# A change to a kernel

A Trainium2 kernel in raw Bass. Each change is traced through the code before it is run; then its result is given, and at the end why.

## The inputs

From the reference program:

~~~python
kernel_name = 'mk_early_fusion_d4_tok_img256_r4_1fc1f6'
~~~

The reference program's inputs, by name, type and shape:

~~~text
x: float32 [8, 3, 96, 96]
txt: float32 [8, 128, 64]
L0_tok_W: float32 [64, 768]
L0_tok_b: float32 [64]
L0_attn_in_proj_w: float32 [256, 64]
L0_attn_in_proj_b: float32 [256]
L0_attn_conv_w: float32 [128, 4]
L0_attn_conv_b: float32 [128]
L0_attn_x_proj_w: float32 [48, 128]
L0_attn_dt_proj_w: float32 [128, 16]
L0_attn_dt_proj_b: float32 [128]
L0_attn_A_log: float32 [128, 16]
L0_attn_D_ssm: float32 [128]
L0_attn_out_proj_w: float32 [64, 128]
L0_attn_out_proj_b: float32 [64]
L0_attn_ln1_g: float32 [64]
L0_attn_ln1_b: float32 [64]
L0_attn_fc1_w: float32 [256, 64]
L0_attn_fc1_b: float32 [256]
L0_attn_fc2_w: float32 [64, 256]
L0_attn_fc2_b: float32 [64]
L0_attn_ln2_g: float32 [64]
L0_attn_ln2_b: float32 [64]
L0_ffn_W1: float32 [64, 256]
L0_ffn_b1: float32 [256]
L0_ffn_Wg: float32 [256, 8]
L0_ffn_bg: float32 [8]
L0_ffn_Wd: float32 [8, 256, 64]
L0_ffn_bd: float32 [8, 64]
L1_attn_Wks: float32 [8, 64, 32]
L1_attn_Wqs: float32 [8, 64, 32]
L1_attn_Wvs: float32 [8, 64, 64]
L1_attn_Wo: float32 [8, 64, 64]
L1_ffn_hl_w: float32 [4, 16, 64]
L1_ffn_hl_b: float32 [4, 16]
L1_ffn_wq: float32 [4, 4, 16, 16]
L1_ffn_wk: float32 [4, 16, 16]
L1_ffn_wv: float32 [4, 16, 16]
L1_ffn_gate_w: float32 [4, 4, 64]
L1_ffn_gate_b: float32 [4, 4]
L1_ffn_ln_g: float32 [16]
L1_ffn_ln_b: float32 [16]
L1_ffn_fc1_w: float32 [16, 16]
L1_ffn_fc1_b: float32 [16]
L1_ffn_fc2_w: float32 [16, 16]
L1_ffn_fc2_b: float32 [16]
L1_ffn_fnorm_g: float32 [16]
L1_ffn_fnorm_b: float32 [16]
L1_ffn_fgate_w: float32 [4, 64]
L2_attn_w_qkv: float32 [1536, 64]
L2_attn_w_out: float32 [64, 512]
L2_attn_b_out: float32 [64]
L2_ffn_ln1_w: float32 [64]
L2_ffn_ln2_w: float32 [64]
L2_ffn_wq: float32 [64, 64]
L2_ffn_wk: float32 [32, 64]
L2_ffn_wv: float32 [32, 64]
L2_ffn_wo: float32 [64, 64]
L2_ffn_router_w: float32 [8, 64]
L2_ffn_w1: float32 [8, 170, 64]
L2_ffn_w2: float32 [8, 64, 170]
L2_ffn_w3: float32 [8, 170, 64]
L3_attn_Wq: float32 [64, 512]
L3_attn_bq: float32 [512]
L3_attn_Wk: float32 [64, 512]
L3_attn_bk: float32 [512]
L3_attn_Wv: float32 [64, 512]
L3_attn_bv: float32 [512]
L3_attn_Wo: float32 [512, 64]
L3_attn_bo: float32 [64]
L3_ffn_gamma: float32 [64]
L3_ffn_beta: float32 [64]
L3_ffn_Wr: float32 [64, 8]
L3_ffn_br: float32 [8]
L3_ffn_W1: float32 [8, 64, 128]
L3_ffn_b1: float32 [8, 128]
L3_ffn_W2: float32 [8, 128, 64]
L3_ffn_b2: float32 [8, 64]
~~~

## The kernel

This version passes the check below. Parts that the changes do not touch are left out, as marked.

~~~python
import math
from contextlib import ExitStack
import numpy as np
import concourse.bass as bass
from concourse import mybir
F32 = mybir.dt.float32
BF16 = mybir.dt.bfloat16
I32 = mybir.dt.int32
U32 = mybir.dt.uint32
ALU = mybir.AluOpType
ACT = mybir.ActivationFunctionType
X = mybir.AxisListType.X
# ... lines 13 to 17 left out
SEQ = N_IMG + N_TXT
TP = SEQ // 2
D = 64
G = 2
U = 2 * G
COLS = G * SEQ
GROUPS = 2
# ... lines 25 to 27 left out
DI, NST, DTR, DCONV = 128, 16, 16, 4
HID2 = 8 * 170
CHUNKS2 = [min(128, HID2 - at) for at in range(0, HID2, 128)]
# ... lines 31 to 33 left out
class Steps:
    def __init__(self, sem):
        self.sem, self.n = sem, 0
    def did(self, ins):
        ins.then_inc(self.sem, 1)
        self.n += 1
    def wait(self, eng):
        eng.wait_ge(self.sem, self.n)
# ... lines 42 to 47 left out
def allocate(nc, ctx, w):
    def sb(name, shape, dt=F32):
        return ctx.enter_context(nc.sbuf_tensor(name, shape, dt))
    w.banks = ctx.enter_context(nc.psum_tensor("banks", [128, 8, BANK], F32))
# ... lines 52 to 54 left out
    w.xT = sb("xT", [128, GROUPS, COLS])
    w.xn = sb("xn", [TP, NT, D])
    w.resid = sb("resid", [TP, 2, 4, 16])
    w.in_first = sb("in_first", [TP, 2, 4, 16], U32)
    w.ident = sb("ident", [128, 128])
# ... lines 60 to 108 left out
    w.a2_Wq = sb("a2_Wq", [128, 4, D])
    w.a2_kT = sb("a2_kT", [128, 8, D])
    w.a2_vT = sb("a2_vT", [128, 8, D])
# ... lines 112 to 124 stand in the diff
    w.a3_Wk = sb("a3_Wk", [128, 8, D])
    w.a3_Wvo = sb("a3_Wvo", [128, 8, D])
    w.a3_bo = sb("a3_bo", [1, D])
    w.f3_g = sb("f3_g", [D, 1])
    w.f3_b = sb("f3_b", [D, 1])
    w.f3_Wr = sb("f3_Wr", [128, 8])
# ... lines 131 to 134 left out
def load_weights(nc, d, w, loaded_p):
    with ExitStack() as ctx:
        def sb(name, shape, dt=F32):
            return ctx.enter_context(nc.sbuf_tensor(name, shape, dt))
        sems = []
        def sem(name):
            sems.append(ctx.enter_context(nc.semaphore(name)))
            return sems[-1]
# ... lines 143 to 164 left out
        n_wo2 = sb("n_wo2", [D, 512])
        n_q2, n_k2 = sb("n_q2", [128, 2, D]), sb("n_k2", [128, 2, D])
# ... lines 167 to 174 stand in the diff
        n_sel_bc = sb("n_sel_bc", [96, 2 * NST, 128])
        n_maskQ = sb("n_maskQ", [128, TP])
# ... lines 177 to 181 left out
        turned, copied_v, copied_a = sem("turned"), sem("copied_v"), sem("copied_a")
        vo_done, decay_exp, centred = sem("vo_done"), sem("decay_exp"), sem("centred")
        cleared = sem("cleared")
        image_in, tok_in, tok_turned, tok_copied, tok_ps, feat_ready, img_turned, img_ready = map(
            sem, ("image_in", "tok_in", "tok_turned", "tok_copied", "tok_ps", "feat_ready", "img_turned", "img_ready"))
        bias_split = sem("bias_split")
        turns = [(n_in[:, c, :], w.inT[0:D, c * 128:(c + 1) * 128]) for c in range(2)]
        turns += [(n_xp[:, :], None)]
        XP = len(turns) - 1
        turns += [(n_dt[:, :], w.dtT[:, :]), (n_out[:, :], w.outT[:, :])]
        turns += [(n_fc1[:, c, :], w.fc1T[0:D, c * 128:(c + 1) * 128]) for c in range(2)]
        turns += [(n_fc2[:, c * 128:(c + 1) * 128], w.fc2T[:, c, :]) for c in range(2)]
        turns += [(n_Wv1[:, 2 * c:2 * c + 2, :].rearrange("p a b -> p (a b)"), a1_WvT[:, c, :]) for c in range(4)]
        turns += [(n_hl[:, :], w.f1_hlT[0:D, :])]
        turns += [(n_fg[:, :], w.f1_fgT[0:D, :])]
        for c in range(4):
            turns += [(n_kv[:, c, :], w.a2_kT[0:D, 2 * c:2 * c + 2, :].rearrange("p a b -> p (a b)")),
                      (n_kv[:, 4 + c, :], w.a2_vT[0:D, 2 * c:2 * c + 2, :].rearrange("p a b -> p (a b)")),
                      (n_wo2[:, c * 128:(c + 1) * 128], w.a2_woT[:, c, :])]
        turns += [(n_v2[:, :], w.f2_vT[0:D, :]), (n_o2[:, :], w.f2_oT[0:D, :]), (n_r2[:, :], w.f2_routerT[0:D, :])]
# ... lines 202 to 208 stand in the diff
        turns += [(n_q[:, n * D:(n + 1) * D], w.f1_qT[0:D, n, :]) for n in range(4)]
        turns += [(n_k[:, n * D:(n + 1) * D], w.f1_kT[0:D, n, :]) for n in range(4)]
        turns += [(n_v[:, :], w.f1_vT[0:D, :]), (n_f1[:, :], w.f1_fc1T[0:D, :]), (n_f2[:, :], w.f1_fc2T[0:D, :])]
        turns += [(n_gate[:, c * 128:(c + 1) * 128], w.f1_gateT[:, c, :]) for c in range(2)]
        turns += [(n_q2[:, c, :], w.f2_qkT[0:D, c, 0, :]) for c in range(2)]
        turns += [(n_k2[:, c, :], w.f2_qkT[0:D, c, 1, :]) for c in range(2)]
        fours = [turns[i:i + 4] for i in range(0, len(turns), 4)]
        assert XP < 4
        def slot(i, j, rows, cols):
            return w.psum[i % 6][0:rows, j * 128:j * 128 + cols]
        block = ctx.enter_context(nc.Block())
        row = lambda ap: ap.rearrange("(a n) -> a n", a=1)
        col = lambda ap: ap.rearrange("(n a) -> n a", a=1)
# ... lines 222 to 226 left out
        to_turn = [
# ... lines 228 to 245 left out
        direct = [
# ... lines 247 to 261 left out
            (n_bias[:, 0, :], row(d["L0_ffn_bd"].rearrange("e n -> (e n)")).broadcast_to([3, 8 * D])),
            (w.a1_Wk[0:D, :, :], d["L1_attn_Wks"].rearrange("h p k -> p h k")),
            (w.a1_Wq[0:D, :, :], d["L1_attn_Wqs"].rearrange("h p k -> p h k")),
            (a1_Wo[:, :, :], d["L1_attn_Wo"].rearrange("(c a) p k -> (a p) c k", a=2)),
            (w.f1_hlT[D:D + 1, :], d["L1_ffn_hl_b"].rearrange("(a n) o -> a (n o)", a=1)),
# ... lines 267 to 273 stand in the diff
            (w.a3_Wk[D:D + 1, :, :], row(d["L3_attn_bk"]).rearrange("a (h k) -> a h k", h=8)),
            (a3_Wo[:, :, :], d["L3_attn_Wo"].rearrange("(c p) k -> p c k", p=128)),
            (w.a3_bo[:, :], row(d["L3_attn_bo"])),
            (w.f3_g[:, :], col(d["L3_ffn_gamma"])),
            (w.f3_b[:, :], col(d["L3_ffn_beta"])),
            (w.f3_Wr[0:D, :], d["L3_ffn_Wr"]),
            (w.f3_Wr[D:D + 1, :], row(d["L3_ffn_br"])),
# ... lines 281 to 283 left out
            (n_bias[:, 1, :], row(d["L3_ffn_b2"].rearrange("e n -> (e n)")).broadcast_to([3, 8 * D])),
# ... lines 285 to 291 left out
        for a, n, k in ((w.m_ln1_g, "L0_attn_ln1_g", D), (w.m_ln1_b, "L0_attn_ln1_b", D),
                        (w.m_ln2_g, "L0_attn_ln2_g", D), (w.m_ln2_b, "L0_attn_ln2_b", D),
                        (w.f1_ln_g, "L1_ffn_ln_g", 16), (w.f1_ln_b, "L1_ffn_ln_b", 16),
# ... lines 295 to 304 stand in the diff
            direct.append((w.f1_fc1T[D:D + 1, 16 * n:16 * n + 16], row(d["L1_ffn_fc1_b"])))
            direct.append((w.f1_fc2T[D:D + 1, 16 * n:16 * n + 16], row(d["L1_ffn_fc2_b"])))
# ... lines 307 to 317 left out
        for n in range(4):
            at = slice(16 * n, 16 * n + 16)
            sparse += [(n_v[at, at], d["L1_ffn_wv"][n]), (n_f1[at, at], d["L1_ffn_fc1_w"]),
                       (n_f2[at, at], d["L1_ffn_fc2_w"]),
                       (n_gate[4 * n:4 * n + 4, 64 * n:64 * n + 64], d["L1_ffn_gate_w"][n])]
# ... lines 323 to 329 stand in the diff
        def all_loaded(eng):
            eng.wait_ge(to_turn_in, 16 * len(to_turn))
# ... lines 332 to 364 left out
        def _(pe):
# ... lines 366 to 376 left out
            last.then_inc(tok_ps, 1)
# ... lines 378 to 385 left out
            pe.wait_ge(to_turn_in, 16 * len(to_turn))
            for i, four in enumerate(fours):
# ... lines 388 to 394 left out
                last.then_inc(turned, 1)
# ... lines 396 to 398 left out
            for i, (vT, wo) in enumerate(((a1_WvT, a1_Wo), (a3_WvT, a3_Wo))):
                rows = vT.shape[2]
# ... lines 401 to 406 left out
        def _(dve):
# ... lines 408 to 413 left out
            dve.wait_ge(tok_ps, 1)
# ... lines 415 to 419 left out
            for i in range(0, len(fours), 2):
                dve.wait_ge(turned, i + 1)
# ... lines 422 to 432 left out
            for i, t in enumerate((w.a2_kT[0:D], w.a2_vT[0:D])):
                dve.tensor_reduce(mean_k[:, i, :], t[:, :, :], X, ALU.add).then_inc(centred, 1)
            for i, t in enumerate((w.a2_kT[0:D], w.a2_vT[0:D])):
                dve.wait_ge(centred, i + 1)
                dve.scalar_tensor_tensor(out=t[:, :, :], in0=wide(mean_k[:, i, :], D), scalar=1.0 / D,
                                         in1=t[:, :, :], op0=ALU.mult, op1=ALU.subtract, reverse1=True)
# ... lines 439 to 441 left out
            dve.tensor_scalar(w.f1_qT[0:D, :, :], w.f1_qT[0:D, :, :], 4.0, None, ALU.mult)
            f2_q, f2_k = w.f2_qkT[0:D, :, 0, :], w.f2_qkT[0:D, :, 1, :]
# ... lines 444 to 452 stand in the diff
                dve.tensor_copy(bias_high[:, :, :], n_bias[:, :, :]).then_inc(bias_split, 1)
                dve.wait_ge(bias_split, 2 * p + 1)
# ... lines 455 to 461 left out
            for i, (t, rows) in enumerate(((w.a1_Wvo, D), (w.a3_Wvo, D + 1))):
# ... lines 463 to 466 left out
        def _(act):
            for i in range(1, len(fours), 2):
                act.wait_ge(turned, i + 1)
# ... lines 470 to 481 left out
def wait_back(steps, eng, back):
    eng.wait_ge(steps.sem, steps.n - back)
def normalize(dve, steps, groups, eps, var_ready, rstd_ready, base, centre=True, ready=None):
    back = len(groups) - 1
# ... lines 486 to 511 left out
def roots(pool, w, all_sums, var_ready, rstd_ready, base):
    for i, sums in enumerate(all_sums):
        pool.wait_ge(var_ready, base + i + 1)
        half = w.neg_half[0:sums.shape[0], 0:sums.shape[1]]
        pool.tensor_tensor(sums, sums, half, ALU.pow).then_inc(rstd_ready, 1)
def tiles(t, g):
    return t[:, g * U:(g + 1) * U, :]
def turn_tokens(pe, w, bank, src):
    f = src.shape[2]
    for u in range(U):
        last = pe.transpose(w.psum[bank][0:f, u * TP:(u + 1) * TP], src[:, u, :], w.ident[0:TP, 0:TP])
    return last
# ... lines 524 to 541 left out
def mamba(nc, d, w):
    Q = NST * GROUPS
    with ExitStack() as ctx:
        def sb(name, shape, dt=F32):
            return ctx.enter_context(nc.sbuf_tensor(name, shape, dt))
        sems = []
        def sem(name):
            sems.append(ctx.enter_context(nc.semaphore(name)))
            return sems[-1]
# ... lines 551 to 556 left out
        gate = sb("gate", [DI, GROUPS, COLS])
# ... lines 558 to 574 left out
        v_step, a_step = Steps(sem("v_step")), Steps(sem("a_step"))
        var_ready, rstd_ready, xn_ready, turned, xT_ready = map(sem, ("var", "rstd", "xn_ready", "turned", "xT_ready"))
# ... lines 577 to 581 left out
        y_ready, mix_ps, mixed, y_turned, yT_ready, fc1_ps, hid_ready, fc2_ps, ffn_ready = map(
            sem, ("y_ready", "mix_ps", "mixed", "y_turned", "yT_ready", "fc1_ps", "hid_ready", "fc2_ps", "ffn_ready"))
# ... lines 584 to 586 left out
        ps = w.psum
# ... lines 588 to 605 left out
        def _(pe):
            for g in range(GROUPS):
                pe.wait_ge(xn_ready, g + 1)
                turn_tokens(pe, w, g, tiles(w.xn, g)).then_inc(turned, 1)
            for g in range(GROUPS):
                pe.wait_ge(xT_ready, g + 1)
# ... lines 612 to 657 left out
            for g in range(GROUPS):
                pe.wait_ge(mixed, g + 1)
                turn_tokens(pe, w, 4 + g, tiles(mix, g)).then_inc(y_turned, 1)
            for g in range(GROUPS):
                pe.wait_ge(yT_ready, g + 1)
# ... lines 663 to 674 left out
        def _(act):
            act.preload_act_table(ACT.Tanh)
            for g in range(GROUPS):
                act.wait_ge(turned, g + 1)
                act.activation(w.xT[0:D, g, :], ps[g][0:D, 0:COLS], ACT.Copy).then_inc(xT_ready, 1)
            for g in range(GROUPS):
                act.wait_ge(xz_ps, 2 * g + 1)
                act.activation(xi_pad[:, g, :, DCONV - 1:], ps[2 + 2 * g][:, 0:COLS].rearrange("p (b t) -> p b t", b=G),
                               ACT.Copy).then_inc(pad_ready, 1)
                act.wait_ge(xz_ps, 2 * g + 2)
                act.activation(gate[:, g, :], ps[3 + 2 * g][:, 0:COLS], ACT.Tanh).then_inc(tanh_ready, 1)
# ... lines 686 to 689 left out
            for g in range(GROUPS):
                act.wait_ge(bcd_ps, g + 1)
                act.activation(dt_low[:, g, :], ps[6 + g][0:DTR, 0:COLS], ACT.Copy).then_inc(low_ready, 1)
# ... lines 693 to 704 left out
            for q in range(Q):
# ... lines 706 to 715 left out
                act.activation(spread_b[:, q % 3, :], ps[2 + q % 3][:, 0:COLS], ACT.Copy).then_inc(b_ready, 1)
            for g in range(GROUPS):
                act.wait_ge(y_turned, g + 1)
                act.activation(w.xT[0:D, g, :], ps[4 + g][0:D, 0:COLS], ACT.Copy).then_inc(yT_ready, 1)
# ... lines 720 to 729 left out
        def _(dve):
# ... lines 731 to 812 left out
            for g in range(GROUPS):
                wait_back(v_step, dve, GROUPS - 1 - g)
                dve.tensor_tensor(y[:, g, :], y[:, g, :], gate[:, g, :], ALU.mult).then_inc(y_ready, 1)
# ... lines 816 to 820 left out
            v_step.wait(dve)
# ... lines 822 to 827 left out
            v_step.wait(dve)
            norm(w.xn, w.xn, 2)
            gains(w.m_ln2_g, w.m_ln2_b, w.xn, v_step.did, dve)
            v_step.wait(dve)
            for g in range(GROUPS):
                v_step.did(dve.tensor_tensor(tiles(w.h, g), tiles(w.h, g), tiles(w.xn, g), ALU.add))
            v_step.wait(dve)
# ... lines 835 to 837 left out
    def sb(name, shape, dt=F32):
        return ctx.enter_context(nc.sbuf_tensor(f"{layer}_{name}", shape, dt))
    def sem(*names):
        new = [ctx.enter_context(nc.semaphore(f"{layer}_{n}")) for n in names]
        sems.extend(new)
        return new if len(new) > 1 else new[0]
# ... lines 844 to 857 left out
def combine(dve, w, steps, gates, prod, y_ps, y_read, summed, banks):
    NT = GROUPS * U
    for i in range(NT + 1):
        if i < NT:
            dve.wait_ge(y_ps, i + 1)
# ... lines 863 to 873 left out
    steps.wait(dve)
def ffn0(nc, d, w):
    NT = GROUPS * U
    with ExitStack() as ctx:
        sb, sem, sems = layer_memory(nc, ctx, "ffn0")
# ... lines 879 to 883 left out
        v_step = Steps(sem("v_step"))
        var_ready, rstd_ready, xn_ready, turned, xT_ready = sem("var", "rstd", "xn_ready", "turned", "xT_ready")
        h_ps, hid_ready, logit_ps, z_ready, ex_ready, y_ps, y_read, summed = sem(
            "h_ps", "hid_ready", "logit_ps", "z_ready", "ex_ready", "y_ps", "y_read", "summed")
        block = ctx.enter_context(nc.Block())
        ps = w.psum
# ... lines 890 to 894 left out
        def _(pe):
            for g in range(GROUPS):
                pe.wait_ge(xn_ready, g + 1)
                turn_tokens(pe, w, g, tiles(w.xn, g)).then_inc(turned, 1)
            for g in range(GROUPS):
                pe.wait_ge(xT_ready, g + 1)
                for c in range(2):
                    pe.matmul(ps[2 + 2 * g + c][:, 0:COLS], w.f0_W1[:, c * 128:(c + 1) * 128], w.xT[:, g, :],
                              start=True, stop=True).then_inc(h_ps, 1)
# ... lines 904 to 911 left out
            for i in range(NT):
# ... lines 913 to 919 left out
                pe.matmul(o, w.ones3[:, 0:TP], w.bias3[:, 0, :], start=False, stop=True
                          ).then_inc(y_ps, 1)
        @block.scalar
        def _(act):
            act.preload_act_table(ACT.Gelu)
            for g in range(GROUPS):
                act.wait_ge(turned, g + 1)
# ... lines 927 to 966 left out
def ffn3(nc, d, w):
    NT = GROUPS * U
    with ExitStack() as ctx:
        sb, sem, sems = layer_memory(nc, ctx, "ffn3")
# ... lines 971 to 975 left out
        v_step = Steps(sem("v_step"))
        var_ready, rstd_ready, xn_ready, turned, xT_ready = sem("var", "rstd", "xn_ready", "turned", "xT_ready")
        h_ps, hid_ready, logit_ps, z_ready, ex_ready, y_ps, y_read, summed = sem(
            "h_ps", "hid_ready", "logit_ps", "z_ready", "ex_ready", "y_ps", "y_read", "summed")
        block = ctx.enter_context(nc.Block())
        ps = w.psum
# ... lines 982 to 1071 left out
        steps.did(dve.scalar_tensor_tensor(out=tiles(z2, g), in0=tiles(hot, g), scalar=NEG, in1=tiles(z, g),
                                           op0=ALU.mult, op1=ALU.add))
# ... lines 1074 to 1084 left out
def attn1(nc, d, w):
    NT, NB = GROUPS * U, G * GROUPS
    W3 = 3 * TP
    with ExitStack() as ctx:
        sb, sem, sems = layer_memory(nc, ctx, "attn1")
# ... lines 1090 to 1096 left out
        v_step = Steps(sem("v_step"))
        var_ready, rstd_ready, xn_ready, turned, xT_ready = sem("var", "rstd", "xn_ready", "turned", "xT_ready")
# ... lines 1099 to 1102 left out
        ps = w.psum
# ... lines 1104 to 1109 left out
        def _(pe):
# ... lines 1111 to 1113 left out
            for g in range(GROUPS):
# ... lines 1115 to 1117 left out
                for c in range(4):
                    wt = (w.a1_Wk, w.a1_Wq)[c // 2][:, 4 * (c % 2):4 * (c % 2) + 4, :]
# ... lines 1120 to 1127 left out
            def scores(b):
# ... lines 1129 to 1131 left out
                for c in range(2):
                    for r in range(4):
                        rows = slice(32 * r, 32 * r + 32)
# ... lines 1135 to 1179 left out
        def _(dve):
# ... lines 1181 to 1193 left out
            def finish(b):
                for t in range(2):
                    dve.wait_ge(o_ps, 2 * b + t + 1)
                    both = w.banks[0:TP, 4 + 2 * t:6 + 2 * t, 0:4 * (D + 1)].rearrange("p c (h n) -> p c h n", h=4)
# ... lines 1198 to 1202 left out
                for t in range(2):
# ... lines 1204 to 1206 left out
                    both = w.banks[0:TP, 4 + 2 * t:6 + 2 * t, 0:4 * (D + 1)].rearrange("p c (h n) -> p c h n", h=4)
# ... lines 1208 to 1224 left out
def attn2(nc, d, w):
    NT, NB = GROUPS * U, G * GROUPS
    with ExitStack() as ctx:
        sb, sem, sems = layer_memory(nc, ctx, "attn2")
# ... lines 1229 to 1236 left out
        v_step = Steps(sem("v_step"))
        var_ready, rstd_ready, xn_ready, turned, xT_ready = sem("var", "rstd", "xn_ready", "turned", "xT_ready")
# ... lines 1239 to 1243 left out
        ps = w.psum
# ... lines 1245 to 1297 left out
        def _(act):
# ... lines 1299 to 1301 left out
            for i in range(NT):
# ... lines 1303 to 1305 left out
                both = w.banks[0:TP, 2 * (i % 3):2 * (i % 3) + 2, :]
# ... lines 1307 to 1352 left out
class Softmax:
# ... lines 1354 to 1374 left out
    def pe_scores(self, pe, h, transposed):
        W3 = self.W3
        for k in range(2):
            tile, at = self.tile_of(h, k), self.at_of(h, k)
            for part in range(2):
                for r in range(4):
                    rows = slice(32 * r, 32 * r + 32)
# ... lines 1382 to 1418 left out
    def dve_maxima(self, dve):
        W3 = self.W3
        dve.wait_ge(self.zeroed, 1)
        for i in range(2 * self.halves):
# ... lines 1423 to 1427 left out
            both = self.w.banks[0:TP, self.s_bank(i):self.s_bank(i) + 2, 0:2 * W3].rearrange("p j (k n) -> p j k n", k=2)
            (k0, i0), (k1, i1) = self.slot_of(h, 0), self.slot_of(h, 1)
            first, step = 4 * k0 + i0, 4 * (k1 - k0) + i1 - i0
            flat = self.maxima[:, blk % 2, :, :, :].rearrange("p k i m -> p (k i) m")
# ... lines 1432 to 1513 left out
def ffn1(nc, d, w):
    NT, NB = GROUPS * U, G * GROUPS
    R = U * 4
    with ExitStack() as ctx:
        sb, sem, sems = layer_memory(nc, ctx, "ffn1")
# ... lines 1519 to 1531 left out
        v_step = Steps(sem("v_step"))
        var_ready, rstd_ready, xn_ready, turned, xT_ready = sem("var", "rstd", "xn_ready", "turned", "xT_ready")
# ... lines 1534 to 1537 left out
        ov_ready, scaled, ov_turned, ovT_ready, gate_ps, gz_ready, gex_ready = sem(
# ... lines 1539 to 1549 left out
        ps = w.psum
        def tok_ps(bank, n=D):
            return ps[bank][0:TP, 0:U * n].rearrange("p (u n) -> p u n", u=U)
# ... lines 1553 to 1576 left out
        def _(pe):
            for g in range(GROUPS):
                pe.wait_ge(xn_ready, g + 1)
                turn_tokens(pe, w, g, tiles(w.xn, g)).then_inc(turned, 1)
            for g in range(GROUPS):
                pe.wait_ge(xT_ready, g + 1)
# ... lines 1583 to 1597 left out
            for i in range(4 * GROUPS):
                g, n = i // 4, i % 4
                for wt, bank, copied, done in ((w.f1_qT, i % 2, q_ready, q_ps), (w.f1_kT, 2 + i % 2, k_ready, k_ps)):
                    if i >= 2:
                        pe.wait_ge(copied, i - 1)
                    pe.matmul(ps[bank][:, 0:COLS], wt[:, n, :], sxT[:, g, :], start=True, stop=True).then_inc(done, 1)
# ... lines 1604 to 1616 left out
            for g in range(GROUPS):
# ... lines 1618 to 1623 left out
                last.then_inc(gate_ps, 1)
            for i, (t, wt, n) in enumerate(((f_n, w.f1_fc1T[:, :], D), (hx, w.f1_fc2T[:, :], D),
                                            (mixed, w.f1_fgT[:, :], 4))):
                for g in range(GROUPS):
                    pe.wait_ge(t_in, i * GROUPS + g + 1)
                    turn_tokens(pe, w, g, tiles(t, g)).then_inc(t_ps, 1)
# ... lines 1630 to 1636 left out
        def _(act):
            act.preload_act_table(ACT.Exp)
            for g in range(GROUPS):
                act.wait_ge(turned, g + 1)
                act.activation(w.xT[0:D, g, :], ps[g][0:D, 0:COLS], ACT.Copy).then_inc(xT_ready, 1)
            for g in range(GROUPS):
                act.wait_ge(sx_ps, g + 1)
                act.activation(sxT[0:D, g, :], ps[2 + g][0:D, 0:COLS], ACT.Copy).then_inc(sxT_ready, 1)
            for g in range(GROUPS):
                act.wait_ge(v_ps, g + 1)
                act.wait_ge(ones_ready, 1)
                act.activation(vals[:, g * U:(g + 1) * U, :, 0:16], ps[7][0:TP, 0:U * D].rearrange(
                    "p (u n k) -> p u n k", u=U, n=4), ACT.Copy).then_inc(v_ready, 1)
# ... lines 1650 to 1654 left out
            for g in range(GROUPS):
                for c in range(2):
                    act.wait_ge(ov_turned, 2 * g + c + 1)
                    act.activation(ovT[:, c, g, :], ps[2 * g + c][:, 0:COLS], ACT.Copy).then_inc(ovT_ready, 1)
# ... lines 1659 to 1661 left out
            for i in range(3):
                for g in range(GROUPS):
                    act.wait_ge(t_ps, i * GROUPS + g + 1)
                    act.activation(w.xT[0:D, g, :], ps[g][0:D, 0:COLS], ACT.Copy).then_inc(t_ready, 1)
# ... lines 1666 to 1669 left out
        def _(dve):
            normalize(dve, v_step, per_group(w.h, w.xn, squares, sums), 1e-5, var_ready, rstd_ready, 0, ready=xn_ready)
            for g in range(GROUPS):
                dve.wait_ge(sx_ps, g + 1)
                dve.tensor_copy(tiles(sx, g), tok_ps(4 + g)).then_inc(sx_read, 1)
# ... lines 1675 to 1682 left out
            def finish(h):
                bank = ps[sm.o_bank(h)][0:TP, :].rearrange("p (m k) -> p m k", k=32)
                v_step.did(dve.reciprocal(den[:, h % 2, :], bank[:, :, 16]))
                v_step.wait(dve)
# ... lines 1687 to 1697 left out
            for g in range(GROUPS):
                dve.wait_ge(gate_ps, g + 1)
# ... lines 1700 to 1727 left out
            for g in range(GROUPS):
                wait_back(v_step, dve, GROUPS - 1)
                both = tiles(mixed, g).rearrange("p (b t) n -> p b (t n)", t=2)
                v_step.did(dve.tensor_tensor(both, both, each(w.resid[:, :, :, :].rearrange("p t n k -> p (t n k)"), G),
                                             ALU.add))
            v_step.wait(dve)
            def heads_norm(src, dst, i, gain, bias):
# ... lines 1735 to 1740 left out
                v_step.wait(dve)
# ... lines 1742 to 1755 left out
            v_step.wait(dve)
# ... lines 1757 to 1782 left out
            v_step.wait(dve)
        return sems
def ffn2(nc, d, w):
    NT, NC = GROUPS * U, len(CHUNKS2)
    with ExitStack() as ctx:
        sb, sem, sems = layer_memory(nc, ctx, "ffn2")
        squares, sums = sb("squares", [TP, NT, D]), sb("sums", [TP, NT])
        rn = sb("rn", [TP, NT, D])
        by_cos, by_sin = sb("by_cos", [128, GROUPS, 2, COLS]), sb("by_sin", [128, GROUPS, 2, COLS])
        vals = sb("vals", [TP, NT, 2, 32])
        den = sb("den", [TP, 2, 16])
# ... lines 1794 to 1799 stand in the diff
        gate_mid = sb("gate_mid", [96, GROUPS, COLS], BF16)
        best, code_max, total = sb("best", [TP, NT]), sb("code_max", [TP, NT]), sb("total", [TP, NT])
        z, z2, code, hot, hot2, ex = (sb(n, [TP, NT, 8]) for n in ("z", "z2", "code", "hot", "hot2", "ex"))
        v_step = Steps(sem("v_step"))
        var_ready, rstd_ready, turn_in, turned, xT_ready = sem("var", "rstd", "turn_in", "turned", "xT_ready")
        ones_ready, qk_ps, rope_read, qk_ready, v_ps, v_ready, att_ps = sem(
            "ones_ready", "qk_ps", "rope_read", "qk_ready", "v_ps", "v_ready", "att_ps")
        h_ps, silu_ready, hh_ready, logit_ps, z_ready, ex_ready, y_ps = sem(
# ... lines 1808 to 1818 stand in the diff
        def _(pool):
            pool.memset(vals[:], 0.0).then_inc(ones_ready, 1)
# ... lines 1821 to 1823 left out
            pool.memset(gate3[:], 0.0).then_inc(gate3_zeroed, 1)
# ... lines 1825 to 1829 left out
        def _(pe):
            def turn(i, src):
                for g in range(GROUPS):
                    pe.wait_ge(turn_in, i * GROUPS + g + 1)
                    turn_tokens(pe, w, 6 + g, tiles(src, g)).then_inc(turned, 1)
            turn(0, rn)
            for g in range(GROUPS):
                pe.wait_ge(xT_ready, g + 1)
# ... lines 1838 to 1853 left out
            for g in range(GROUPS):
                pe.wait_ge(sm.o_read, g + 1)
                for u in range(U):
                    last = pe.transpose(ps[6 + g][0:D, u * TP:(u + 1) * TP], heads[:, g, u % 2, u // 2, :],
                                        w.ident[0:TP, 0:TP])
                last.then_inc(turned, 1)
            for g in range(GROUPS):
                pe.wait_ge(xT_ready, GROUPS + g + 1)
                for u in range(U):
# ... lines 1863 to 1902 stand in the diff
                for g in range(GROUPS):
                    act.wait_ge(turned, i * GROUPS + g + 1)
                    act.activation(w.xT[0:D, g, :], ps[6 + g][0:D, 0:COLS], ACT.Copy).then_inc(xT_ready, 1)
            act.preload_act_table(ACT.Exp)
            turn(0)
            for g in range(GROUPS):
                act.wait_ge(v_ps, g + 1)
                act.wait_ge(ones_ready, 1)
                act.activation(vals[:, g * U:(g + 1) * U, :, 0:16], ps[4 + g][0:TP, 0:U * 32].rearrange(
# ... lines 1912 to 1929 stand in the diff
                normalize(dve, v_step, per_group(w.xn, rn, squares, sums), 1e-6, var_ready, rstd_ready, i * GROUPS,
                          centre=False, ready=turn_in)
            normalize(dve, v_step, per_group(w.h, w.xn, squares, sums), 1e-5, var_ready, rstd_ready, 0)
            v_step.wait(dve)
            rms(1)
            for g in range(GROUPS):
                for j, (part, table) in enumerate(((by_cos, w.rope_cos), (by_sin, w.rope_sin))):
                    dve.wait_ge(qk_ps, 2 * g + j + 1)
                    both = w.banks[:, 2 * j:2 * j + 2, 0:COLS].rearrange("p c (b t) -> p c b t", b=G)
                    turns = table[:, :].unsqueeze(1).unsqueeze(1).broadcast_to([128, 2, G, SEQ])
                    dve.tensor_tensor(part[:, g, :, :].rearrange("p c (b t) -> p c b t", b=G), both, turns, ALU.mult
# ... lines 1941 to 1947 left out
            def finish(g):
                bank = ps[sm.o_bank(g)][0:TP, :].rearrange("p (m k) -> p m k", k=32)
                v_step.did(dve.reciprocal(den[:, g % 2, :], bank[:, :, 16]))
                v_step.wait(dve)
                for t in range(2):
                    for s in range(2):
                        at = slice(8 * t + 4 * s, 8 * t + 4 * s + 4)
                        out = heads[:, g, t, :, :].rearrange("p c (j s k) -> p (c j) s k", j=2, s=2)[:, :, s, :]
                        v_step.did(dve.tensor_tensor(out, bank[:, at, 0:16], wide(den[:, g % 2, at], 16), ALU.mult))
                v_step.wait(dve)
                dve.sem_inc(sm.o_read, 1)
            sm.dve_weights(dve, finish)
            for g in range(GROUPS):
                dve.wait_ge(att_ps, g + 1)
                v_step.did(dve.tensor_tensor(tiles(w.xn, g), tiles(w.xn, g), tok_ps(g), ALU.add))
            v_step.wait(dve)
            rms(2)
            for g in range(GROUPS):
                dve.wait_ge(logit_ps, g + 1)
                v_step.did(dve.tensor_reduce(best[:, g * U:(g + 1) * U], tok_ps(g, 8), X, ALU.max))
            for g in range(GROUPS):
                wait_back(v_step, dve, GROUPS - 1 - g)
                dve.tensor_tensor(tiles(z, g), tok_ps(g, 8), wide(best[:, g * U:(g + 1) * U], 8), ALU.subtract
                                  ).then_inc(z_ready, 1)
            dve.wait_ge(z_ready, GROUPS)
# ... lines 1973 to 1981 stand in the diff
            def over_groups(f, back=GROUPS - 1):
                for g in range(GROUPS):
# ... lines 1984 to 1993 left out
            v_step.wait(dve)
            dve.wait_ge(gate3_zeroed, 1)
            for g in range(GROUPS):
                for p in range(3):
                    last = dve.tensor_tensor(tiles(gate3, g)[:, :, 32 * p:32 * p + 8], tiles(hot, g),
                                             wide(total[:, g * U:(g + 1) * U], 8), ALU.mult)
                last.then_inc(gate3_ready, 1)
            for g in range(1, GROUPS):
# ... lines 2002 to 2011 stand in the diff
            for g in range(GROUPS):
                wait_back(v_step, dve, GROUPS - 1 - g)
                dve.tensor_copy(gateT[32:64, g, :], gate_mid[32:64, g, :])
                dve.tensor_tensor(gateT[64:96, g, :], gate_rest[64:96, g, :], gate_mid[64:96, g, :], ALU.subtract
# ... lines 2016 to 2032 stand in the diff
    NT = GROUPS * U
    STEPS = 2 * U
# ... lines 2035 to 2040 left out
    with ExitStack() as ctx:
        sb, sem, sems = layer_memory(nc, ctx, "attn3")
# ... lines 2043 to 2053 left out
        v_step = Steps(sem("v_step"))
        var_ready, rstd_ready, xn_ready, turned, xT_ready = sem("var", "rstd", "xn_ready", "turned", "xT_ready")
# ... lines 2056 to 2065 left out
        ps = w.psum
# ... lines 2067 to 2071 left out
        def flat(t, j):
# ... lines 2073 to 2083 left out
        def _(pe):
            for g in range(GROUPS):
                pe.wait_ge(xn_ready, g + 1)
                turn_tokens(pe, w, g, tiles(w.xn, g)).then_inc(turned, 1)
            def queries_keys(i):
                g, c = i // 4, i % 4
                pe.wait_ge(xT_ready, g + 1)
# ... lines 2091 to 2096 left out
                for wt, bank, done in ((w.a3_Wq, q_bank(i), q_ps), (w.a3_Wk, q_bank(i) + 1, k_ps)):
                    pe.matmul(ps[bank][:, 0:COLS], wt[:, 2 * c:2 * c + 2, :].rearrange("p h k -> p (h k)"),
                              w.xT[:, g, :], start=True, stop=True).then_inc(done, 1)
            def values(i):
                if i >= 2:
                    pe.wait_ge(v_ready, i - 1)
                pe.matmul(ps[6 + i % 2][0:TP, :], w.xT[:, i // U, i % U * TP:(i % U + 1) * TP],
                          w.a3_Wvo[:, :, :].rearrange("p h n -> p (h n)"), start=True, stop=True).then_inc(v_ps, 1)
# ... lines 2105 to 2131 left out
            def scores(j):
# ... lines 2133 to 2136 left out
                for par in range(2):
                    rows = slice(64 * par, 64 * par + 64)
# ... lines 2139 to 2169 left out
        def _(act):
            for g in range(GROUPS):
                act.wait_ge(turned, g + 1)
                act.activation(w.xT[0:D, g, :], ps[g][0:D, 0:COLS], ACT.Copy).then_inc(xT_ready, 1)
            def keys(i):
                act.wait_ge(k_ps, i + 1)
                act.activation(kf[:, i // 4, i % 4, :], ps[q_bank(i) + 1][:, 0:COLS], ACT.Copy).then_inc(k_ready, 1)
            def values(i):
                act.wait_ge(v_ps, i + 1)
                act.activation(vals[:, i, :], ps[6 + i % 2][0:TP, :], ACT.Copy, scale=1.0 / TURN).then_inc(v_ready, 1)
# ... lines 2180 to 2196 left out
            def square(j):
                i = j % STEPS
                act.wait_ge(z_ready, j + 1)
                act.activation(flat(damp, i), flat(z, i), ACT.Square).then_inc(square_ready, 1)
# ... lines 2201 to 2213 left out
            def sines(j):
                i = j % STEPS
                act.wait_ge(rest_ready, j + 1)
                act.activation(flat(frac, i), flat(frac, i), ACT.Sin, scale=BELOW_2PI).then_inc(sin_ready, 1)
# ... lines 2218 to 2223 left out
            def copy_turned(j):
# ... lines 2225 to 2227 left out
                act.activation(aT[:, j % 2, :, :], w.banks[0:TP, 4:6, 0:4 * TP], ACT.Copy).then_inc(aT_ready, 1)
# ... lines 2229 to 2269 left out
        def _(dve):
# ... lines 2271 to 2280 left out
            def stage(j, s):
# ... lines 2282 to 2313 left out
                elif s == 10:
                    dve.wait_ge(turns_ready, j + 1)
                    dve.tensor_tensor(flat(frac, i), f, flat(frac, i), ALU.subtract).then_inc(rest_ready, 1)
                elif s == 9:
                    dve.wait_ge(z_ready, j + 1)
                    dve.tensor_tensor(flat(damp, i), f, f, ALU.mult).then_inc(square_ready, 1)
                else:
# ... lines 2321 to 2323 left out
                    dve.tensor_scalar(flat(frac, i), f, MAGIC, -MAGIC, ALU.add, ALU.add).then_inc(turns_ready, 1)
            def product(j):
# ... lines 2326 to 2328 left out
                dve.tensor_tensor(flat(damp, i), flat(frac, i), flat(damp, i), ALU.mult).then_inc(prod_ready, 1)
            def sum_up(j):
# ... lines 2331 to 2333 left out
                dve.tensor_tensor(flat(damp, i), flat(damp, i), flat(cosine, j % 2), ALU.add).then_inc(sum_ready, 1)
            def times_weight(j):
                i = j % STEPS
                dve.wait_ge(sum_ready, j + 1)
                dve.tensor_tensor(flat(frac, i), flat(damp, i), flat(z, i), ALU.mult).then_inc(a_ready, 1)
# ... lines 2339 to 2376 left out
def early_fusion(nc, d, out):
    w = Core()
    with ExitStack() as ctx:
# ... lines 2380 to 2382 left out
        def clear(sems):
            engines = (nc.sync, nc.scalar, nc.vector, nc.gpsimd, nc.tensor)
            for i, s in enumerate(sems):
# ... lines 2386 to 2406 left out
def constants():
# ... lines 2408 to 2413 left out
    sel_expert = np.zeros((96, HID2), np.float32)
# ... lines 2415 to 2424 left out
        at = 32 * r + 1
# ... lines 2426 to 2453 left out
~~~

## The check

Each version is built for the chip and then run in the instruction-level simulator with its race detector on. The run must end, and the outputs must be finite and agree with the reference within bounds. A version can fail by a data race, a semaphore race, a deadlock, NaN or inf, wrong values, a read of memory that it has not written, or a refusal by the build. The simulator fills memory that was never written with NaN and refuses most reads of bytes that still belong to an earlier tile.

## Change 1, to the kernel above

~~~diff
--- before.py
+++ after.py
@@ -112,13 +112,12 @@
     w.a2_woT = sb("a2_woT", [128, 4, D])
     w.a2_M = sb("a2_M", [128, G * GROUPS, D])
     w.f2_ln1 = sb("f2_ln1", [D, 1])
-    w.f2_ln2 = sb("f2_ln2", [D, 1])
+    w.f2_ln2 = sb("f2_ln2", [2 * D, 1])
     w.f2_qkT = sb("f2_qkT", [128, 2, 2, 128])
     w.f2_vT = sb("f2_vT", [128, 32])
     w.f2_oT = sb("f2_oT", [128, D])
     w.f2_routerT = sb("f2_routerT", [128, 8])
-    w.f2_w1T = sb("f2_w1T", [128, HID2])
-    w.f2_w3T = sb("f2_w3T", [128, HID2])
+    w.f2_w13 = sb("f2_w13", [128, HID2])
     w.f2_w2T = sb("f2_w2T", [128, len(CHUNKS2), D])
     w.sel_expert = sb("sel_expert", [96, HID2], BF16)
     w.a3_Wq = sb("a3_Wq", [128, 8, D])
@@ -167,8 +166,7 @@
         n_v2 = sb("n_v2", [32, D])
         n_o2 = sb("n_o2", [D, D])
         n_r2 = sb("n_r2", [8, D])
-        n_w1 = sb("n_w1", [128, len(CHUNKS2), D])
-        n_w3 = sb("n_w3", [128, len(CHUNKS2), D])
+        n_w13 = sb("n_w13", [128, len(CHUNKS2), 2, D])
         n_sel_expert = sb("n_sel_expert", [96, HID2])
         n_w2 = sb("n_w2", [D, 8, 170])
         n_Wv3 = sb("n_Wv3", [D + 1, 8, D])
@@ -202,7 +200,7 @@
         w2_flat = n_w2[:, :, :].rearrange("p e f -> p (e f)")
         for c, rows in enumerate(CHUNKS2):
             at = slice(128 * c, 128 * c + rows)
-            turns += [(n_w1[0:rows, c, :], w.f2_w1T[0:D, at]), (n_w3[0:rows, c, :], w.f2_w3T[0:D, at]),
+            turns += [(n_w13[0:rows, c, :, :].rearrange("p a k -> p (a k)"), w.f2_w13[:, at]),
                       (w2_flat[:, at], w.f2_w2T[0:rows, c, :])]
         turns += [(n_Wv3[:, 2 * c:2 * c + 2, :].rearrange("p a b -> p (a b)"), a3_WvT[:, c, :]) for c in range(4)]
         n_plain = len(turns) // 4
@@ -267,7 +265,8 @@
             (w.f1_gate_b[:, :], d["L1_ffn_gate_b"].rearrange("(a n) o -> a (n o)", a=1)),
             (w.a2_Wq[:, :, :], d["L2_attn_w_qkv"][0:512, :].rearrange("(c p) k -> p c k", p=128)),
             (w.f2_ln1[:, :], col(d["L2_ffn_ln1_w"])),
-            (w.f2_ln2[:, :], col(d["L2_ffn_ln2_w"])),
+            (w.f2_ln2[0:D, :], col(d["L2_ffn_ln2_w"])),
+            (w.f2_ln2[D:2 * D, :], col(d["L2_ffn_ln2_w"])),
             (w.a3_Wq[0:D, :, :], d["L3_attn_Wq"].rearrange("p (h k) -> p h k", h=8)),
             (w.a3_Wk[0:D, :, :], d["L3_attn_Wk"].rearrange("p (h k) -> p h k", h=8)),
             (w.a3_Wq[D:D + 1, :, :], row(d["L3_attn_bq"]).rearrange("a (h k) -> a h k", h=8)),
@@ -295,10 +294,10 @@
                         (w.f1_fn_g, "L1_ffn_fnorm_g", 16), (w.f1_fn_b, "L1_ffn_fnorm_b", 16)):
             direct.append((a[:, :], spread(d[n], TP)))
         whole = 128 * (HID2 // 128)
-        for tile, name in ((n_w1, "L2_ffn_w1"), (n_w3, "L2_ffn_w3")):
+        for a, name in ((0, "L2_ffn_w1"), (1, "L2_ffn_w3")):
             flat = d[name].rearrange("e f k -> (e f) k")
-            to_turn += [(tile[:, 0:whole // 128, :], flat[0:whole].rearrange("(c p) k -> p c k", p=128)),
-                        (tile[0:HID2 - whole, whole // 128, :], flat[whole:HID2])]
+            to_turn += [(n_w13[:, 0:whole // 128, a, :], flat[0:whole].rearrange("(c p) k -> p c k", p=128)),
+                        (n_w13[0:HID2 - whole, whole // 128, a, :], flat[whole:HID2])]
         for b in range(G * GROUPS):
             direct.append((w.a2_M[D:D + 1, b, :], row(d["L2_attn_b_out"])))
         for n in range(4):
@@ -323,7 +322,7 @@
         zero = [n_q, n_k, n_v, n_f1, n_f2, n_gate, n_q2, n_k2]
         below = [t[D:128] for t in (w.inT, w.fc1T, w.f0_W1, w.a1_Wk, w.a1_Wq, w.a1_Wvo, w.f1_hlT, w.f1_qT, w.f1_kT, w.f1_vT,
                                     w.f1_fc1T, w.f1_fc2T, w.f1_fgT, w.a2_kT, w.a2_vT, w.a2_M, w.f2_qkT, w.f2_vT,
-                                    w.f2_oT, w.f2_routerT, w.f2_w1T, w.f2_w3T, w.a3_Wq, w.a3_Wk, w.a3_Wvo, w.f3_Wr,
+                                    w.f2_oT, w.f2_routerT, w.a3_Wq, w.a3_Wk, w.a3_Wvo, w.f3_Wr,
                                     w.f3_W1, w.xT)]
         rest = [(w.ones_row[:, :], 1.0), (w.ones3[:, :], 1.0), (w.neg_half[:, :], -0.5), (w.in_first[:], 1), (w.resid[:], 0.0),
                 (w.xT[D:D + 1, :, :], 1.0)]
@@ -444,9 +443,8 @@
             dve.tensor_scalar(f2_q, f2_q, w.f2_ln1[:, 0:1], 0.25, ALU.mult, ALU.mult)
             dve.tensor_scalar(f2_k, f2_k, w.f2_ln1[:, 0:1], None, ALU.mult)
             dve.tensor_scalar(w.f2_vT[0:D, :], w.f2_vT[0:D, :], w.f2_ln1[:, 0:1], None, ALU.mult)
-            for t in (w.f2_w1T, w.f2_w3T):
-                dve.tensor_scalar(t[0:D, :], t[0:D, :], w.f2_ln2[:, 0:1], None, ALU.mult)
-            dve.tensor_scalar(w.f2_routerT[0:D, :], w.f2_routerT[0:D, :], w.f2_ln2[:, 0:1], None, ALU.mult)
+            dve.tensor_scalar(w.f2_w13[:, :], w.f2_w13[:, :], w.f2_ln2[:, 0:1], None, ALU.mult)
+            dve.tensor_scalar(w.f2_routerT[0:D, :], w.f2_routerT[0:D, :], w.f2_ln2[0:D, 0:1], None, ALU.mult)
             for p in range(2):
                 if p:
                     dve.wait_ge(bias_split, 2)
@@ -1794,6 +1792,8 @@
         heads = sb("heads", [TP, GROUPS, 2, 2, D])
         act1 = sb("act1", [128, 3, COLS])
         hh = sb("hh", [128, NC, GROUPS, COLS])
+        x2T = sb("x2T", [128, GROUPS, COLS])
+        yT = sb("yT", [128, COLS])
         gate3 = sb("gate3", [TP, NT, 96])
         gateT = sb("gateT", [96, GROUPS, COLS], BF16)
         gate_rest = sb("gate_rest", [96, GROUPS, COLS])
@@ -1808,11 +1808,13 @@
             "h_ps", "silu_ready", "hh_ready", "logit_ps", "z_ready", "ex_ready", "y_ps")
         gate3_zeroed, gate3_ready, gate_turned, gateT_ready, gate_ps, gated = sem(
             "gate3_zeroed", "gate3_ready", "gate_turned", "gateT_ready", "gate_ps", "gated")
+        yT_ready, y_turned = sem("yT_ready", "y_turned")
         sm = Softmax(w, GROUPS, 1, 1, lambda h, k: h, lambda h, k: k * SEQ, lambda h, k: (0, 2 * k),
                      lambda h, t, j, k: vals[:, h * U + 2 * k + t, j, :], sem)
         sm.memory(sb, GROUPS)
         block = ctx.enter_context(nc.Block())
         ps = w.psum
+        H_BANKS = (2, 4, 6)
         def tok_ps(bank, n=D):
             return ps[bank][0:TP, 0:U * n].rearrange("p (u n) -> p u n", u=U)
         @block.gpsimd
@@ -1863,40 +1865,54 @@
                     last = pe.matmul(ps[g][0:TP, u * D:(u + 1) * D], w.xT[:, g, u * TP:(u + 1) * TP], w.f2_oT[:, :],
                                      start=True, stop=True)
                 last.then_inc(att_ps, 1)
-            turn(1, rn)
+            for g in range(GROUPS):
+                pe.wait_ge(turn_in, GROUPS + g + 1)
+                for u in range(U):
+                    both = rn[:, g * U + u, :].unsqueeze(1).broadcast_to([TP, 2, D])
+                    last = pe.transpose(ps[6 + g][:, u * TP:(u + 1) * TP], both, w.ident[0:TP, 0:TP])
+                last.then_inc(turned, 1)
             for g in range(GROUPS):
                 pe.wait_ge(xT_ready, 2 * GROUPS + g + 1)
                 for u in range(U):
-                    last = pe.matmul(ps[g][0:TP, u * 8:(u + 1) * 8], w.xT[:, g, u * TP:(u + 1) * TP],
+                    last = pe.matmul(ps[g][0:TP, u * 8:(u + 1) * 8], x2T[:, g, u * TP:(u + 1) * TP],
                                      w.f2_routerT[:, :], start=True, stop=True)
                 last.then_inc(logit_ps, 1)
             for q in range(NC * GROUPS):
                 g, c = q // NC, q % NC
-                if q >= 2:
-                    pe.wait_ge(silu_ready, q - 1)
-                    pe.wait_ge(hh_ready, q - 1)
-                for i, wt in enumerate((w.f2_w1T, w.f2_w3T)):
-                    pe.matmul(ps[2 + 2 * (q % 2) + i][0:CHUNKS2[c], 0:COLS], wt[:, 128 * c:128 * c + CHUNKS2[c]],
-                              w.xT[:, g, :], start=True, stop=True).then_inc(h_ps, 1)
+                if q >= 3:
+                    pe.wait_ge(silu_ready, q - 2)
+                    pe.wait_ge(hh_ready, q - 2)
+                for i in range(2):
+                    half = slice(i * D, (i + 1) * D)
+                    last = pe.matmul(ps[H_BANKS[q % 3] + i][0:CHUNKS2[c], 0:COLS],
+                                     w.f2_w13[half, 128 * c:128 * c + CHUNKS2[c]], x2T[half, g, :],
+                                     start=True, stop=True)
+                last.then_inc(h_ps, 1)
             for g in range(GROUPS):
                 pe.wait_ge(gate3_ready, g + 1)
-                turn_tokens(pe, w, 6 + g, tiles(gate3, g)).then_inc(gate_turned, 1)
+                turn_tokens(pe, w, g, tiles(gate3, g)).then_inc(gate_turned, 1)
             pe.wait_ge(hh_ready, NC * GROUPS)
-            for g in range(GROUPS):
-                pe.wait_ge(gateT_ready, g + 1)
-                for c in range(NC):
-                    q = g * NC + c
-                    if q >= 4:
-                        pe.wait_ge(gated, q - 3)
-                    pe.matmul(ps[2 + q % 4][0:CHUNKS2[c], 0:COLS], w.sel_expert[:, 128 * c:128 * c + CHUNKS2[c]],
-                              gateT[:, g, :], start=True, stop=True).then_inc(gate_ps, 1)
-            for g in range(GROUPS):
-                pe.wait_ge(gated, (g + 1) * NC)
-                for u in range(U):
-                    for c, rows in enumerate(CHUNKS2):
-                        last = pe.matmul(ps[g][0:TP, u * D:(u + 1) * D], hh[0:rows, c, g, u * TP:(u + 1) * TP],
-                                         w.f2_w2T[0:rows, c, :], start=(c == 0), stop=(c == NC - 1))
-                last.then_inc(y_ps, 1)
+            def gate(q):
+                c, g = q // GROUPS, q % GROUPS
+                if q >= 4:
+                    pe.wait_ge(gated, q - 3)
+                pe.matmul(ps[2 + q % 4][0:CHUNKS2[c], 0:COLS], w.sel_expert[:, 128 * c:128 * c + CHUNKS2[c]],
+                          gateT[:, g, :], start=True, stop=True).then_inc(gate_ps, 1)
+            pe.wait_ge(gateT_ready, GROUPS)
+            for q in range(4):
+                gate(q)
+            for c, rows in enumerate(CHUNKS2):
+                pe.wait_ge(gated, GROUPS * (c + 1))
+                for g in range(GROUPS):
+                    last = pe.matmul(ps[6][g * D:(g + 1) * D, 0:COLS], w.f2_w2T[0:rows, c, :], hh[0:rows, c, g, :],
+                                     start=(c == 0), stop=(c == NC - 1))
+                for q in range(GROUPS * (c + 2), min(GROUPS * (c + 3), GROUPS * NC)):
+                    gate(q)
+            last.then_inc(y_ps, 1)
+            pe.wait_ge(yT_ready, 1)
+            for u in range(U):
+                last = pe.transpose(ps[7][0:TP, u * 128:(u + 1) * 128], yT[:, u * TP:(u + 1) * TP], w.ident[:, :])
+            last.then_inc(y_turned, 1)
         @block.scalar
         def _(act):
             def turn(i):
@@ -1912,18 +1928,22 @@
                     "p (u n k) -> p u n k", u=U, n=2), ACT.Copy).then_inc(v_ready, 1)
             sm.act_weights(act)
             turn(1)
-            turn(2)
+            for g in range(GROUPS):
+                act.wait_ge(turned, 2 * GROUPS + g + 1)
+                act.activation(x2T[:, g, :], ps[6 + g][:, 0:COLS], ACT.Copy).then_inc(xT_ready, 1)
             for g in range(GROUPS):
                 act.wait_ge(z_ready, g + 1)
                 act.activation(tiles(ex, g), tiles(z, g), ACT.Exp).then_inc(ex_ready, 1)
             act.preload_act_table(ACT.Silu)
             for q in range(NC * GROUPS):
-                act.wait_ge(h_ps, 2 * q + 1)
+                act.wait_ge(h_ps, q + 1)
                 if q >= 3:
                     act.wait_ge(hh_ready, q - 2)
                 rows = CHUNKS2[q % NC]
-                act.activation(act1[0:rows, q % 3, :], ps[2 + 2 * (q % 2)][0:rows, 0:COLS], ACT.Silu
+                act.activation(act1[0:rows, q % 3, :], ps[H_BANKS[q % 3]][0:rows, 0:COLS], ACT.Silu
                                ).then_inc(silu_ready, 1)
+            act.wait_ge(y_ps, 1)
+            act.activation(yT[:, :], ps[6][:, 0:COLS], ACT.Copy).then_inc(yT_ready, 1)
         @block.vector
         def _(dve):
             def rms(i):
@@ -1973,9 +1993,9 @@
             def hidden(g):
                 for c, rows in enumerate(CHUNKS2):
                     q = g * NC + c
-                    dve.wait_ge(h_ps, 2 * q + 2)
+                    dve.wait_ge(h_ps, q + 1)
                     dve.wait_ge(silu_ready, q + 1)
-                    dve.tensor_tensor(hh[0:rows, c, g, :], act1[0:rows, q % 3, :], ps[3 + 2 * (q % 2)][0:rows, 0:COLS],
+                    dve.tensor_tensor(hh[0:rows, c, g, :], act1[0:rows, q % 3, :], ps[H_BANKS[q % 3] + 1][0:rows, 0:COLS],
                                       ALU.mult).then_inc(hh_ready, 1)
             hidden(0)
             top_two(dve, v_step, w, z, z2, code, code_max, hot, hot2, best)
@@ -2002,10 +2022,10 @@
                 hidden(g)
             for g in range(GROUPS):
                 dve.wait_ge(gate_turned, g + 1)
-                v_step.did(dve.tensor_copy(gateT[:, g, :], ps[6 + g][0:96, 0:COLS]))
+                v_step.did(dve.tensor_copy(gateT[:, g, :], ps[g][0:96, 0:COLS]))
             for g in range(GROUPS):
                 wait_back(v_step, dve, GROUPS - 1)
-                v_step.did(dve.tensor_tensor(gate_rest[:, g, :], ps[6 + g][0:96, 0:COLS], gateT[:, g, :], ALU.subtract))
+                v_step.did(dve.tensor_tensor(gate_rest[:, g, :], ps[g][0:96, 0:COLS], gateT[:, g, :], ALU.subtract))
             for g in range(GROUPS):
                 wait_back(v_step, dve, GROUPS - 1)
                 v_step.did(dve.tensor_copy(gate_mid[:, g, :], gate_rest[:, g, :]))
@@ -2016,17 +2036,17 @@
                                   ).then_inc(gateT_ready, 1)
             dve.wait_ge(hh_ready, NC * GROUPS)
             for q in range(NC * GROUPS):
-                g, c = q // NC, q % NC
+                c, g = q // GROUPS, q % GROUPS
                 rows = CHUNKS2[c]
                 dve.wait_ge(gate_ps, q + 1)
                 dve.tensor_tensor(hh[0:rows, c, g, :], hh[0:rows, c, g, :], ps[2 + q % 4][0:rows, 0:COLS], ALU.mult
                                   ).then_inc(gated, 1)
-            for g in range(GROUPS):
-                dve.wait_ge(y_ps, g + 1)
-                v_step.did(dve.tensor_tensor(tiles(w.xn, g), tiles(w.xn, g), tok_ps(g), ALU.add))
-            for g in range(GROUPS):
-                wait_back(v_step, dve, GROUPS - 1)
-                v_step.did(dve.tensor_tensor(tiles(w.h, g), tiles(w.h, g), tiles(w.xn, g), ALU.add))
+            v_step.did(dve.tensor_tensor(w.h[:, :, :], w.h[:, :, :], w.xn[:, :, :], ALU.add))
+            v_step.wait(dve)
+            dve.wait_ge(y_turned, 1)
+            by_group = w.h[:, :, :].rearrange("p (g u) n -> p g u n", g=GROUPS)
+            v_step.did(dve.tensor_tensor(by_group, by_group, ps[7][0:TP, :].rearrange(
+                "p (u g n) -> p g u n", u=U, g=GROUPS), ALU.add))
             v_step.wait(dve)
         return sems
 def attn3(nc, d, w):
~~~

### Trace

1. Hunks in order:
- Persistent tiles: `f2_ln2` grows to [128,1]; `f2_w1T` and `f2_w3T` become one `f2_w13` [128,1360].
- Staging: `n_w1`/`n_w3` become `n_w13` [128,11,2,64].
- `turns`: two entries per chunk instead of three.
- `direct`: a second load of `f2_ln2`, rows 64:128.
- `to_turn`: the same four loads, into the halves of `n_w13`.
- `below`: the two old tiles leave.
- Folding of ln2: one scale over `f2_w13`; the router uses rows 0:D.
- ffn2: new `x2T`, `yT`, `yT_ready`, `y_turned`, `H_BANKS`.
- PE: doubled transpose to banks 6/7, router from `x2T`, row halves for hidden, gate turns to banks 0/1, interleaved gate/w2, transposed y in bank 6, turn back in bank 7.
- ACT: `x2T` copy, `h_ps` by one per q, `yT` copy.
- DVE: new banks, gating order c-major, new final adds.

2. Is `f2_w13` fully written, its `below` memset being gone? Source `n_w13[0:rows, c, :, :]` flattened is [rows,128]; its transpose is [128,rows] into `w.f2_w13[:, at]`. Chunks 0..9 give 1280 columns and chunk 10 gives 80, so all 1360 columns have all 128 rows. Rows 0:64 hold w1, rows 64:128 hold w3. `n_w13` chunk 10 is loaded in rows 0:80 only, and only those are read.

3. Does the shorter `turns` upset the grouping? Plain entries before: 30 + 33 + 4 = 67, `n_plain` 16. Now 30 + 22 + 4 = 56, `n_plain` 14 exactly. The 17 sparse ones bring 73, so 19 fours instead of 21. Both are odd, so DVE still takes the last one. `n_plain` and the loops follow `len`. The bodies of the copy loops are left out; printed parts use formulas only.

4. `f2_ln2`: both halves are loaded from the same [64] vector. The scale over 128 partitions has a 128-row scalar, and the router slice has 64 on both. Which waits precede the scale is unprinted, but it stands where the old scales stood, and `direct` is a list whose wait is presumably by its length.

5. Space: persistent falls by 1360*4 = 5440 B. ffn2 adds 3*COLS*4 B. The slice `0:2 * W3` of a 512-word bank holds 6*TP, so TP ≤ 85, COLS ≤ 340 and the addition is at most 4080 B. Less than is saved. `n_w13` equals the two old tiles.

6. The doubled transpose: `rn[:, g*U+u, :]` becomes [TP,2,64] with step 0, output [128,TP]. A repeated stationary column is a legal step along the partition; the Trainium skill puts the restriction on dim 0 alone, and that one is unchanged. Would the builder refuse a three-dimensional input to `transpose`? Its shape test is not printed. The free count is 128, equal to the output rows. This remains a small doubt.

7. Counts of turned/xT_ready: turn(0) gives 2, heads give 4, the doubled one 6. ACT waits for `2 * GROUPS + g + 1` = 5, 6; PE waits for xT_ready 5, 6. Banks 6/7 were last read at xT_ready 3, 4, both waited on by PE before the att matmuls. The ACT copy reads 128 written rows, so `x2T` is full.

8. Router: `x2T` rows 64:128 now hold x instead of a one and zeros. `w.f2_routerT` is still in `below`, so those rows multiply by 0 finite values. Values unchanged.

9. Hidden: K=64 halves, lhsT and rhs both start at 0 or both at 64. Row tiles of one q write banks H and H+1, never one bank, which is what the skill's PSUM page requires of different row tiles. q=0 uses 2/3, q=1 4/5, q=2 6/7, q=3 2/3. Is one `h_ps` on the second matmul enough for bank H? The TensorE page states matmuls complete in program order, also across tiles, so yes. q=3 waits silu_ready 1 and hh_ready 1: q=0 read. q=21 waits 19: q=18 read, and 21%3 = 18%3 = 0. q=2 into 6/7 follows xT_ready 6, so the ACT reads are over. ACT and DVE wait `h_ps` q+1; total 22.

10. Gate turns into banks 0/1: last readers are the DVE max and subtraction on `tok_ps(g, 8)`. DVE waits z_ready 2 before `gate3_ready`, so PE's wait orders them. `gate_rest` reads the same bank g. Nobody writes banks 0/1 afterwards.

11. Gate loop: q=0..3 need no bank wait beyond `hh_ready` 22, which implies every silu read, as DVE waited silu_ready first. c=0: wait gated 2; two matmuls; gate(4) waits 1, gate(5) waits 2. c=5: wait 12; gates 14, 15 wait 11, 12. c=8: gates 20, 21. c=9 and c=10 have empty ranges; c=10 waits gated 22. DVE handles q in the same order `q // GROUPS, q % GROUPS`. At the wait for 2(c+1), gates up to 2c+3 have been issued, so no cycle exists. `gateT_ready` reaches 2 without needing PE's later work.

12. Accumulation in bank 6: g=0 writes partitions 0:64, g=1 writes 64:128, interleaved over c. Does the second start clear the first group's bits? The zero region is bank × quadrants written; quadrants 0,1 and 2,3 are disjoint. Both are column tiles with row start 0, so no row-tile conflict. Bank 6's last readers, q=20 of hidden, are covered by hh_ready 22. K is 80 for c=10, and `hh` and `f2_w2T` rows 0:80 are written.

13. Return path: ACT waits y_ps 1, copies 128 rows to `yT`; PE waits yT_ready, transposes [128,TP] with the full identity to [TP,128] at u*128; 4*128 = 512 words, exactly one bank. Bank 7's readers are over. DVE waits y_turned 1. Column u*128+g*64+n maps to tile g*U+u, matching `(g u)` in `by_group`. Three free dims, one PSUM input: legal.

14. Final sum: h+xn, wait, then +y. Old waits on `y_ps` by DVE leave; the only PSUM read left is under y_turned. `xn` was last written before an explicit `v_step.wait`. Sum order differs only in rounding.

15. Weighing: no ordering or value fault appears. The riskiest new access is bank 6 with two interleaved groups, closed by the `g * D:(g + 1) * D` slices on separate quadrants. What remains is builder acceptance of the step-0 transpose input and the unprinted copy loops. The forecast is a pass.

Verdict before the run: it passes the check (chance of passing: 84 in 100).

### Result

The version was refused by the build.

~~~text
AssertionError: matmul: the stationary operand (lhsT) lowers to [[512, 82], [0, 2], [1, 64]], which must be a [K, M] pattern with exactly one free dimension (got 3 dims including the partition dim); slice or rearrange lhsT so its free dims merge (the compiler back end: "RHS AP can only have one free dimension")
  line 2471, in kernel: early_fusion(nc, d, out)
  line 2412, in early_fusion: clear(layer(nc, d, w))
  line 1831, in ffn2: @block.tensor
  line 1872, in _: last = pe.transpose(ps[6 + g][:, u * TP:(u + 1) * TP], both, w.ident[0:TP, 0:TP])
~~~

## Trying a fix

The message is a build refusal of the stationary operand of the new transpose. `both` is `rn[:, g * U + u, :].unsqueeze(1).broadcast_to([TP, 2, D])`: a row of NT * D = 512 elements over TP = 82 partitions gives [512, 82], the repeat gives [0, 2], and D gives [1, 64]. A step of 0 cannot merge with the run of 64, so two free dimensions remain where one is allowed. Step 6 judged the step legal and left the shape test as a doubt. Replacing `turn(1, rn)` by this line set it off. The repair can fill partitions 0:64 and 64:128 of the bank from plain [TP, D] operands. Two transposes per tile do that with no extra tile or wait. The other printed stationary operands that the change adds have one free dimension.

~~~diff
--- before.py
+++ after.py
@@ -1869,6 +1869,7 @@
                 pe.wait_ge(turn_in, GROUPS + g + 1)
                 for u in range(U):
-                    both = rn[:, g * U + u, :].unsqueeze(1).broadcast_to([TP, 2, D])
-                    last = pe.transpose(ps[6 + g][:, u * TP:(u + 1) * TP], both, w.ident[0:TP, 0:TP])
+                    for i in range(2):
+                        last = pe.transpose(ps[6 + g][i * D:(i + 1) * D, u * TP:(u + 1) * TP], rn[:, g * U + u, :],
+                                            w.ident[0:TP, 0:TP])
                 last.then_inc(turned, 1)
             for g in range(GROUPS):
~~~

Each stationary operand is now [82, 64] with one free dimension. The halves start at partitions 0 and 64, separate quadrants, and nothing accumulates. `turned` still rises once per group, on the last of 8 transposes, so ACT's waits for 5 and 6 hold and `x2T` gets all 128 rows. The new risk is a transpose output that starts at partition 64; the w2 matmul also writes there. A fault later in the build or the run may still show. Chance of passing: 86 in 100.

The patched version was refused by the build.

~~~text
DOES NOT COMPILE: (Matmult: I-4475)Source Kernel "kernel:"File "kernel.py",line 1872 [INTERNAL_ERROR] [NCC_IBIR151] PSUM partition on transpose matrix multiplication outputs must be 0, got partition 64 instead!
[cut]
~~~

### A second try, on top of the first

The first fault is gone: the stationary operand is no longer refused. The patch fell short in its output. The new message, whose stack is cut, names line 1872 and says that a transpose output must start at PSUM partition 0, but got 64. With i = 1 the slice `i * D:(i + 1) * D` is 64:128, so every second transpose has that start. The rows 64:128 must therefore come from an instruction that is not a transpose. An ordinary matmul computes lhsT.T @ rhs, so `rn[:, g * U + u, :]` against the identity gives the same [D, TP] values, and by the Trainium skill's TensorE page its output may be placed at a column tile of its own. The first half stays a transpose at partition 0. The other printed transposes, gate turns and `yT` included, write from partition 0.

~~~diff
--- before.py
+++ after.py
@@ -1869,7 +1869,7 @@
                 pe.wait_ge(turn_in, GROUPS + g + 1)
                 for u in range(U):
-                    for i in range(2):
-                        last = pe.transpose(ps[6 + g][i * D:(i + 1) * D, u * TP:(u + 1) * TP], rn[:, g * U + u, :],
-                                            w.ident[0:TP, 0:TP])
+                    pe.transpose(ps[6 + g][0:D, u * TP:(u + 1) * TP], rn[:, g * U + u, :], w.ident[0:TP, 0:TP])
+                    last = pe.matmul(ps[6 + g][D:2 * D, u * TP:(u + 1) * TP], rn[:, g * U + u, :],
+                                     w.ident[0:TP, 0:TP], start=True, stop=True)
                 last.then_inc(turned, 1)
             for g in range(GROUPS):
~~~

The refused form is gone; the product with the identity adds only zeros to each value. The matmul's `start` covers quadrants 2 and 3, apart from the transpose's 0 and 1, and no sum stays open. `turned` still rises once per group, on the last instruction. Router logits use only rows 0:64, since the other weights are 0. What remains is a plain matmul at partition 64, which the w2 product needs too, and a later hidden refusal. Chance of passing: 87 in 100.

The patched version passed the check.

The build accepts the identity matmul at partition 64, and the simulated outputs agree; nothing was run on a chip. The patch removes the refused operand and keeps the doubled `x2T`; the single 128-row transpose per tile becomes a transpose and a matmul. "Two transposes per tile do that" fell with the first run. "The rows 64:128 must therefore come from an instruction that is not a transpose" is too strong: by the two messages the bar is on a stationary operand with two free dimensions and on a transpose output that starts above partition 0. One transpose at partition 0 of a [TP, 128] tile that holds the `rn` row twice side by side breaks neither rule; it was not run.

## Why change 1 failed

The first message gives the rule: the free dimensions of a stationary operand have to merge into one. Two repeats merge with a run of 64 only if the outer step is 64, and a repeat has step 0. The first try met a second rule, also the build's: a float32 transpose output in PSUM starts at partition 0. An ordinary float32 matmul is not held to it. Before the change, `turn_tokens` kept both rules, with `src[:, u, :]` as input and rows `0:f` as output.

On a chip. The build refuses this version, so no program exists and nothing reaches a chip.

The trace in hindsight. Step 6 reached the deciding operand and let it go. It called the step-0 repeat "a legal step along the partition" because the Trainium skill's SBUF page restricts only dim 0. That page states how a compute operand addresses partitions. It does not grant the stationary operand several free dimensions. The step then weighed "The free count is 128, equal to the output rows", which compares sizes and leaves the pattern's form unchecked, and step 15 kept the matter as a remainder.

Printed code gave a warning. The same change flattens its other doubled operand with `n_w13[0:rows, c, :, :].rearrange("p a k -> p (a k)")`, and attn3 flattens its weights with `.rearrange("p h k -> p (h k)")`. Those pairs are contiguous and merge to one step. Writing out `both` gives steps 0 and 1 with counts 2 and 64, which do not merge.

The other counts hold on a recount: 56 plain turns, 19 fours, `xT_ready` 5 and 6, and the gate order. The second refusal came from the first try's own output slice, not from a line of the change. The w2 matmul of step 12, which also writes `ps[6][g * D:(g + 1) * D, 0:COLS]` from partition 64, is unaltered in the patched version, which passed.

To carry over. When a change feeds a broadcast or multi-dimensional view to a matmul or transpose as the stationary operand, write out its [step, count] pairs and check that the free ones merge into one; a step-0 repeat in front of a unit-step run does not. Check the output too: in float32, as here, a transpose has to start at PSUM partition 0, while a plain matmul may start at partition 64.
